# A change to a kernel

A Trainium2 kernel in Tile for eight cores. Each change is traced through the code before it is run; then its result is given, and at the end why.

## The inputs

From the reference program:

~~~python
kernel_name = 'mk_prb_d1_jaxref_r4_92c536'
~~~

The reference program's inputs, by name, type and shape, before any split over the cores:

~~~text
L0_attn_x: bfloat16 [4, 1024, 256]
L0_attn_W_qkv: bfloat16 [256, 768]
L0_attn_b_qkv: bfloat16 [768]
L0_attn_W_out: bfloat16 [256, 256]
L0_attn_b_out: bfloat16 [256]
L0_ffn_w_gate: bfloat16 [16, 256]
L0_ffn_w1_e: bfloat16 [16, 128, 256]
L0_ffn_w3_e: bfloat16 [16, 128, 256]
L0_ffn_w2_e: bfloat16 [16, 256, 128]
L0_ffn_w1_s: bfloat16 [256, 256]
L0_ffn_w3_s: bfloat16 [256, 256]
L0_ffn_w2_s: bfloat16 [256, 256]
~~~

## The kernel

This version passes the check below.

~~~python
import contextlib
import numpy as np
import ml_dtypes
import concourse.bass as bass
import concourse.tile as tile
from concourse import mybir
AF = mybir.ActivationFunctionType
OP = mybir.AluOpType
BF = mybir.dt.bfloat16
F32 = mybir.dt.float32
I32 = mybir.dt.int32
AX = mybir.AxisListType
ET = mybir.EngineType
C0 = 54.0
BMAX = 128.0
MMAX = 10.0
def input_shard_spec():
    return {"L0_attn_x": (("core_a", "core_b"), None, None)}
NCB = 128 + 4 * 128 + 8 + 64
def _tables():
    bf = ml_dtypes.bfloat16
    cb = np.zeros((128, NCB), np.float32)
    cb[:, :128] = np.eye(128)
    for gg in range(2):
        for j in range(4):
            for r in range(16):
                src = 16 * (4 * gg + j)
                cb[src + r, 128 + gg * 256 + 32 * j + r] = 1.0
                rot, sg = (r + 8, -1.0) if r < 8 else (r - 8, 1.0)
                cb[src + rot, 128 + gg * 256 + 128 + 32 * j + r] = sg
                cb[src + r, 640 + 4 * gg + j] = 1.0
                for hg in range(2):
                    g = 2 * hg + gg
                    cb[32 * j + r, 648 + g * 16 + 4 * g + j] = 1.0
    cf = np.zeros((128, 32), np.float32)
    for b in range(4):
        cf[:, 16 + 4 * b : 16 + 5 * b] = 1.0
    for v in range(4):
        cf[32 * v : 32 * v + 32, v % 2] = 1.0
        cf[32 * v : 32 * v + 32, 2 + v % 2] = -1.0
        cf[32 * v + 16, 4] = -4.0 * C0
        cf[32 * v + 16, 5] = 1.0
    inv = 1.0 / 10000.0 ** (np.arange(0, 16, 2, dtype=np.float64) / 16)
    ang = np.arange(1024)[None, :] * inv[:, None]
    cos, sin = np.cos(ang), np.sin(ang)
    tb = np.zeros((128, 2, 1024), np.float32)
    for p in range(128):
        tb[p, 0] = cos[p % 8]
        tb[p, 1] = sin[p % 8]
    return cb.astype(bf), cf, tb.astype(bf)
def kernel(tc: tile.TileContext, ins: dict, outs: list) -> None:
    nc = tc.nc
    cb_np, cf_np, tb_np = _tables()
    cb_d = nc.inline_tensor(cb_np, name="cbt")
    cf_d = nc.inline_tensor(cf_np, name="cft")
    tb_d = nc.inline_tensor(tb_np, name="ropet")
    x2 = ins["L0_attn_x"][0]
    wqkv, bqkv = ins["L0_attn_W_qkv"], ins["L0_attn_b_qkv"]
    wout, bout = ins["L0_attn_W_out"], ins["L0_attn_b_out"]
    wg = ins["L0_ffn_w_gate"]
    w1e, w3e, w2e = ins["L0_ffn_w1_e"], ins["L0_ffn_w3_e"], ins["L0_ffn_w2_e"]
    w1s, w3s, w2s = ins["L0_ffn_w1_s"], ins["L0_ffn_w3_s"], ins["L0_ffn_w2_s"]
    out = outs[0]
    with contextlib.ExitStack() as es:
        cp = es.enter_context(tc.sbuf_pool(name="const", bufs=1))
        wk = es.enter_context(tc.sbuf_pool(name="work", bufs=3))
        pp = es.enter_context(tc.psum_pool(name="ps", bufs=2))
        dp = es.enter_context(tc.tile_pool(name="dram", bufs=1, space=bass.MemoryType.DRAM))
        BUFS = {"s": 2, "g": 1, "u": 1, "a0": 1, "a1": 1}
        def ps(shape, dtype, tag, name):
            return pp.tile(shape, dtype, tag=tag, bufs=BUFS[tag], name=name)
        xt = cp.tile([128, 8, 256], BF, name="xt")
        cb = cp.tile([128, NCB], BF, name="cb")
        brow = cp.tile([6, 128], BF, name="brow")
        cf = cp.tile([128, 32], F32, name="cf")
        wn = cp.tile([128, 2, 768], BF, name="wn")
        tb = cp.tile([128, 2, 1024], BF, name="tb")
        bor = cp.tile([1, 256], BF, name="bor")
        wo = cp.tile([128, 2, 256], BF, name="wo")
        w1T = cp.tile([128, 2, 18 * 128], BF, name="w1T")
        w3T = cp.tile([128, 2, 18 * 128], BF, name="w3T")
        wx = cp.tile([128, 2, 18 * 128], BF, name="wx")
        w2T = cp.tile([128, 18, 256], BF, name="w2T")
        wgT = cp.tile([128, 2, 16], BF, name="wgT")
        xrT = cp.tile([128, 2, 512], BF, name="xrT")
        tq = cp.tile([128, 2, 512], BF, name="tq")
        xo = cp.tile([128, 4, 256], BF, name="xo")
        ones = cp.tile([128, 128], BF, name="ones")
        warm = cp.tile([128, 1], F32, name="warm")
        epst = cp.tile([128, 1], F32, name="epst")
        zb = cp.tile([128, 512], BF, name="zb")
        w1f = w1e[:, :, :].rearrange("e f h -> (e f) h")
        w3f = w3e[:, :, :].rearrange("e f h -> (e f) h")
        w2f = w2e[:, :, :].rearrange("e h f -> (e h) f")
        mv = cp.tile([128, 8, 2], F32, name="mv")
        rstd = cp.tile([128, 8], F32, name="rstd")
        nmr = cp.tile([128, 8], F32, name="nmr")
        xn = cp.tile([128, 8, 256], BF, name="xn")
        mhalf = cp.tile([128, 4], F32, name="mhalf")
        def root(b):
            sl = slice(4 * b, 4 * b + 4)
            nc.vector.tensor_scalar(out=rstd[:, sl], in0=mv[:, sl, 1], scalar1=1e-5, scalar2=None, op0=OP.add)
            nc.gpsimd.tensor_tensor(out=rstd[:, sl], in0=rstd[:, sl], in1=mhalf[:], op=OP.pow)
        def norm(b, tiles):
            sl = slice(4 * b, 4 * b + 4)
            nc.vector.scalar_tensor_tensor(out=nmr[:, sl], in0=mv[:, sl, 0], scalar=-1.0, in1=rstd[:, sl], op0=OP.mult, op1=OP.mult)
            for i in tiles:
                nc.vector.tensor_scalar(
                    out=xn[:, i, :], in0=xt[:, i, :], scalar1=rstd[:, i : i + 1], scalar2=nmr[:, i : i + 1],
                    op0=OP.mult, op1=OP.add,
                )
        def norm_act(tiles):
            for i in tiles:
                nc.scalar.activation(out=xn[:, i, :], in_=xt[:, i, :], func=AF.Identity, scale=rstd[:, i : i + 1], bias=nmr[:, i : i + 1])
        with tc.manual_schedule(engines={ET.SP, ET.Activation, ET.Pool, ET.DVE}):
            for b in range(4):
                eng = (nc.sync, nc.scalar)[b % 2]
                eng.dma_start(out=xt[:, 2 * b : 2 * b + 2, :], in_=x2[b * 256 : (b + 1) * 256, :].rearrange("(t p) c -> p t c", p=128))
            nc.gpsimd.dma_start(out=cb[:], in_=cb_d[:, :])
            nc.gpsimd.dma_start(out=brow[:], in_=bqkv[:].rearrange("(o n) -> o n", n=128))
            nc.scalar.dma_start(out=cf[:], in_=cf_d[:, :])
            nc.scalar.dma_start(out=wn[:], in_=wqkv[:, :].rearrange("(k p) n -> p k n", p=128))
            nc.scalar.dma_start(out=tb[:], in_=tb_d[:, :, :])
            nc.scalar.dma_start(out=wo[:], in_=wout[:, :].rearrange("(k p) n -> p k n", p=128))
            nc.scalar.dma_start(out=bor[:], in_=bout[:].rearrange("(o n) -> o n", o=1))
            nc.vector.memset(epst[:], 0.0)
            nc.vector.memset(mhalf[:], -0.5)
            nc.vector.memset(zb[:], 0.0)
            nc.vector.memset(ones[:], 1.0)
            nc.scalar.activation(out=warm[:], in_=epst[:], func=AF.Tanh)
            pid = nc.partition_id()
            half = pid % 2
            own = half * 512
            nc.gpsimd.dma_start(out=tq[:], in_=tb_d[:, :, bass.ds(own, 512)])
            st = cp.tile([128, 8, 6], F32, name="st")
            for i in range(8):
                nc.vector.bn_stats(out=st[:, i, :], in_=xt[:, i, :])
                if i > 0:
                    nc.vector.bn_aggr(out=mv[:, i - 1, :], in_=st[:, i - 1, :])
                if i == 4:
                    root(0)
            nc.vector.bn_aggr(out=mv[:, 7, :], in_=st[:, 7, :])
            root(1)
            nc.gpsimd.dma_start(out=xo[:], in_=x2[bass.ds(own, 512), :].rearrange("(t p) c -> p t c", p=128))
            nc.sync.dma_start_transpose(out=xrT[:], in_=x2[bass.ds(own, 512), :])
            nc.sync.dma_start_transpose(out=wgT[:], in_=wg[:, :])
            nc.sync.dma_start_transpose(out=w1T[:, :, 2048:2304], in_=w1s[:, :])
            nc.sync.dma_start_transpose(out=w3T[:, :, 2048:2304], in_=w3s[:, :])
            nc.sync.dma_start_transpose(out=w2T[:, 16:18, :], in_=w2s[:, :])
            def swap(c0, c1):
                nc.sync.dma_start(out=wx[0:64, :, c0:c1], in_=w1T[64:128, :, c0:c1])
                nc.sync.dma_start(out=wx[64:128, :, c0:c1], in_=w3T[0:64, :, c0:c1])
            for q in range(4):
                nc.sync.dma_start_transpose(out=w1T[:, :, q * 512 : (q + 1) * 512], in_=w1f[q * 512 : (q + 1) * 512, :])
                nc.sync.dma_start_transpose(out=w3T[:, :, q * 512 : (q + 1) * 512], in_=w3f[q * 512 : (q + 1) * 512, :])
                if q == 0:
                    swap(2048, 2304)
                nc.sync.dma_start_transpose(
                    out=w2T[:, q * 4 : (q + 1) * 4, :].rearrange("p e h -> p (e h)").rearrange("p (o n) -> p o n", o=1),
                    in_=w2f[q * 1024 : (q + 1) * 1024, :],
                )
                if q > 0:
                    swap(q * 512 - 512, q * 512)
            swap(1536, 2048)
        ident = cb[:, 0:128]
        bm8 = cb[:, 640:648]
        def sel(gg, s):
            return cb[:, 128 + gg * 256 + s * 128 : 256 + gg * 256 + s * 128]
        acc = [ps([128, 512], F32, f"a{r}", f"acc{r}") for r in range(2)]
        for r in range(2):
            nc.tensor.matmul(acc[r][:], lhsT=zb[64 * r : 64 * r + 64, 0:128], rhs=zb[64 * r : 64 * r + 64, :], start=True, stop=True)
        xnT = cp.tile([128, 2, 1024], BF, name="xnT")
        bcol = cp.tile([128, 8], F32, name="bcol")
        xoT = cp.tile([128, 2, 512], BF, name="xoT")
        xs = cp.tile([128, 2, 512], BF, name="xs")
        def warmup(k):
            for i in range(k):
                nc.tensor.matmul(acc[i % 2][:], lhsT=zb[:, 0:128], rhs=zb[:], start=True, stop=True)
        def tpose(b):
            for k in range(2):
                pt = ps([128, 512], BF, "gu"[k], "pt")
                for i in range(4):
                    nc.tensor.transpose(pt[:, i * 128 : (i + 1) * 128], xn[:, 4 * b + i, k * 128 : (k + 1) * 128], ident)
                if b == 1:
                    nc.vector.tensor_copy(out=xnT[:, k, b * 512 : (b + 1) * 512], in_=pt[:])
                else:
                    nc.scalar.copy(out=xnT[:, k, b * 512 : (b + 1) * 512], in_=pt[:])
        Qz = cp.tile([128, 4, 2, 512], BF, name="Qz")
        Kf = cp.tile([128, 4, 1024], BF, name="Kf")
        sq = [cp.tile([128, 1536], BF, name=f"sq{h}") for h in range(2)]
        ksum = cp.tile([128, 4, 2], F32, name="ksum")
        mq = cp.tile([16, 4], F32, name="mq")
        kqb = [cp.tile([128, 1536], BF, name=f"kqb{h}") for h in range(2)]
        kr = [cp.tile([128, 2, 1024], BF, name=f"kr{h}") for h in range(2)]
        qr = [cp.tile([128, 2, 512], BF, name=f"qr{h}") for h in range(2)]
        Qf = [cp.tile([128, 512], BF, name=f"Qf{g}") for g in range(4)]
        def kproj(hg, hf, dst):
            for k in range(2):
                nc.tensor.matmul(dst, lhsT=wn[:, k, 256 + hg * 128 : 384 + hg * 128], rhs=xnT[:, k, hf * 512 : (hf + 1) * 512], start=(k == 0), stop=(k == 1))
        def qproj(hg, dst):
            for k in range(2):
                nc.tensor.matmul(dst, lhsT=wn[:, k, hg * 128 : (hg + 1) * 128], rhs=xoT[:, k, :], start=(k == 0), stop=(k == 1))
        def kbias(hg, hf, src):
            nc.scalar.activation(out=kqb[hg][:, 512 + hf * 512 : 1024 + hf * 512], in_=src, func=AF.Identity, bias=bcol[:, 2 + hg : 3 + hg])
        def qbias(hg, cs, src):
            nc.scalar.activation(out=kqb[hg][:, cs], in_=src[:, cs], func=AF.Identity, bias=bcol[:, hg : hg + 1])
        def krope(hg, hf):
            hs = slice(hf * 512, hf * 512 + 512)
            nc.vector.tensor_tensor(out=kr[hg][:, :, hs], in0=kqb[hg][:, 512 + hf * 512 : 1024 + hf * 512].unsqueeze(1).to_broadcast([128, 2, 512]), in1=tb[:, :, hs], op=OP.mult)
        def qrope(hg, cs):
            nc.vector.tensor_tensor(out=qr[hg][:, :, cs], in0=kqb[hg][:, cs].unsqueeze(1).to_broadcast([128, 2, cs.stop - cs.start]), in1=tq[:, :, cs], op=OP.mult)
        def ksel(hg, hf, dsts):
            for s in range(2):
                for gg in range(2):
                    rs = slice(64 * gg, 64 * gg + 64)
                    nc.tensor.matmul(dsts[gg], lhsT=sel(gg, s)[rs], rhs=kr[hg][rs, s, hf * 512 : hf * 512 + 512], start=(s == 0), stop=(s == 1))
        def qsel(hg, cs, dsts):
            for s in range(2):
                for gg in range(2):
                    rs = slice(64 * gg, 64 * gg + 64)
                    nc.tensor.matmul(dsts[gg][:, cs], lhsT=sel(gg, s)[rs], rhs=qr[hg][rs, s, cs], start=(s == 0), stop=(s == 1))
        def kfin(g, hf, src):
            nc.scalar.activation(out=Kf[:, g, hf * 512 : hf * 512 + 512], in_=src, func=AF.Identity, bias=cf[:, 5:6], accum_out=ksum[:, g, hf : hf + 1])
        def qfin(g, cs, src):
            nc.vector.tensor_scalar(out=Qf[g][:, cs], in0=src[:, cs], scalar1=cf[:, 4:5], scalar2=None, op0=OP.add)
        def mask(g, cs, eng=nc.vector):
            for jj in range(2):
                eng.tensor_scalar(out=Qz[:, g, jj, cs], in0=Qf[g][:, cs], scalar1=cf[:, jj : jj + 1], scalar2=None, op0=OP.mult)
        def squares(hg):
            nc.gpsimd.tensor_tensor(out=sq[hg][:], in0=kqb[hg][:], in1=kqb[hg][:], op=OP.mult)
        def guard_a():
            pn = ps([128, 12, 16], F32, "g", "pn")
            for hg in range(2):
                for i in range(12):
                    nc.tensor.matmul(pn[:, i, hg * 8 : hg * 8 + 8], lhsT=sq[hg][:, i * 128 : (i + 1) * 128], rhs=bm8, start=True, stop=True)
            mx = cp.tile([128, 2, 16], BF, name="mx")
            nc.vector.tensor_reduce(out=mx[:, 0, :], in_=pn[:, 0:4, :].rearrange("p t h -> p h t"), axis=AX.X, op=OP.max)
            nc.vector.tensor_reduce(out=mx[:, 1, :], in_=pn[:, 4:12, :].rearrange("p t h -> p h t"), axis=AX.X, op=OP.max)
            ks2 = cp.tile([128, 4], BF, name="ks2")
            kss = cp.tile([128, 4], F32, name="kss")
            nc.vector.tensor_tensor(out=kss[:], in0=ksum[:, :, 0], in1=ksum[:, :, 1], op=OP.add)
            nc.vector.tensor_scalar(out=kss[:], in0=kss[:], scalar1=BMAX / MMAX / 1024.0, scalar2=None, op0=OP.mult)
            nc.vector.tensor_tensor(out=ks2[:], in0=kss[:], in1=kss[:], op=OP.mult)
            return mx, ks2
        def guard_b(mx, ks2):
            pnt = ps([16, 512], BF, "u", "pnt")
            for s in range(2):
                nc.tensor.transpose(pnt[:, s * 128 : s * 128 + 128], mx[:, s, :], ident)
            pkb = ps([16, 8], F32, "g", "pkb")
            for g in range(4):
                nc.tensor.matmul(pkb[:, 0:1], lhsT=cb[:, 648 + g * 16 : 664 + g * 16], rhs=ks2[:, g : g + 1], start=(g == 0), stop=(g == 3))
            nc.vector.tensor_reduce(out=mq[:, 0:2], in_=pnt[:, 0:256].rearrange("p (s n) -> p s n", s=2), axis=AX.X, op=OP.max)
            nc.vector.tensor_tensor(out=mq[:, 2:3], in0=mq[:, 1:2], in1=pkb[:, 0:1], op=OP.max)
            nc.vector.tensor_tensor(out=mq[:, 3:4], in0=mq[:, 0:1], in1=mq[:, 2:3], op=OP.mult)
            fl = cp.tile([16, 1], BF, name="fl")
            nc.vector.tensor_scalar(out=fl[:], in0=mq[:, 3:4], scalar1=(4.0 * BMAX) ** 2, scalar2=None, op0=OP.is_lt)
            return fl
        fi = cp.tile([1, 1], I32, name="fi")
        def guard_c(fl):
            pf = ps([1, 8], F32, "u", "pf")
            nc.tensor.matmul(pf[:, 0:1], lhsT=fl[:], rhs=ones[0:16, 0:1], start=True, stop=True)
            nc.vector.tensor_copy(out=fi[:], in_=pf[:, 0:1])
        def true_max():
            idf = wk.tile([128, 128], F32, name="idf", bufs=1)
            nc.vector.tensor_copy(out=idf[:], in_=ident)
            M = wk.tile([128, 4, 128], F32, name="M", bufs=1)
            nc.vector.memset(M[:], 0.0)
            Kl, Ql = Kf[:].rearrange("p g k -> p (g k)"), Qz[:].rearrange("p g j q -> p (g j q)")
            with tc.For_i(0, 4) as g:
                kg, qg = sq[0][:, 0:1024], sq[1][:, 0:1024]
                nc.vector.tensor_copy(out=kg, in_=Kl[:, bass.ds(g * 1024, 1024)])
                nc.vector.tensor_copy(out=qg, in_=Ql[:, bass.ds(g * 1024, 1024)])
                for j in range(4):
                    rs = slice(64 * (j // 2), 64 * (j // 2) + 64)
                    for qt in range(4):
                        sp = ps([128, 2, 512], F32, "s", "sp")
                        for hf in range(2):
                            nc.tensor.matmul(
                                sp[:, hf, :], lhsT=qg[rs, j % 2 * 512 + qt * 128 : j % 2 * 512 + qt * 128 + 128],
                                rhs=kg[rs, hf * 512 : hf * 512 + 512], start=True, stop=True,
                            )
                        nc.vector.tensor_reduce(out=M[:, qt, 32 * j + 16 : 32 * j + 17], in_=sp[:].rearrange("p a b -> p (a b)"), axis=AX.X, op=OP.max)
                MT = ps([128, 512], F32, "g", "MT")
                for qt in range(4):
                    nc.tensor.transpose(MT[:, qt * 128 : (qt + 1) * 128], M[:, qt, :], idf[:])
                for jj in range(2):
                    qd = Ql[:, bass.ds(g * 1024 + jj * 512, 512)]
                    nc.vector.scalar_tensor_tensor(out=qd, in0=MT[:], scalar=cf[:, 2 + jj : 3 + jj], in1=qd, op0=OP.mult, op1=OP.add)
        def again(w, n):
            Kl, Vl = Kf[:].rearrange("p g k -> p (g k)"), Va[:].rearrange("p t h d -> p (t h d)")
            for r in range(2):
                nc.tensor.matmul(acc[r][:], lhsT=zb[64 * r : 64 * r + 64, 0:128], rhs=zb[64 * r : 64 * r + 64, :], start=True, stop=True)
            with tc.For_i(0, n) as kt:
                s = ps([128, 2, 512], F32, "s", "s")
                kg = wk.tile([128, 128], BF, name="kg1", bufs=2)
                vg = wk.tile([128, 68], BF, name="vg", bufs=2)
                nc.vector.tensor_copy(out=kg[:], in_=Kl[:, bass.ds(kt * 128 + w * 1024, 128)])
                nc.vector.tensor_copy(out=vg[:], in_=Vl[:, bass.ds(kt * 272 + w * 68, 68)])
                for r in range(2):
                    rs = slice(64 * r, 64 * r + 64)
                    nc.tensor.matmul(s[:, r, :], lhsT=kg[rs, :], rhs=Qz[rs, w, :, 0:256], start=True, stop=True)
                p = kr[0][:, 0, :]
                nc.scalar.activation(out=p, in_=s[:].rearrange("p a b -> p (a b)"), func=AF.Exp, scale=0.25)
                for b in range(8):
                    o = 256 + b * 17
                    for r in range(2):
                        rs = slice(64 * r, 64 * r + 64)
                        nc.tensor.matmul(
                            acc[r][:, o : o + 17], lhsT=p[rs, b * 128 : (b + 1) * 128],
                            rhs=vg[rs, b // 2 * 17 : b // 2 * 17 + 17], start=False, stop=True, skip_group_check=True,
                        )
        cbc = [cp.tile([128, 4, 2, 16, 32], BF, name=f"cbc{c}") for c in range(2)]
        def gate():
            pg = ps([128, 128], F32, "u", "pg")
            for i in range(4):
                for k in range(2):
                    nc.tensor.matmul(pg[:, i * 16 : (i + 1) * 16], lhsT=xrT[:, k, i * 128 : (i + 1) * 128], rhs=wgT[:, k, :], start=(k == 0), stop=(k == 1))
            for k in range(2):
                nc.tensor.matmul(pg[:, 64:80], lhsT=ones[:], rhs=wgT[:, k, :], start=(k == 0), stop=(k == 1))
            yield
            V, G = nc.vector, nc.gpsimd
            pgs = cp.tile([128, 5, 16], F32, name="pgs")
            V.tensor_copy(out=pgs[:], in_=pg[:, 0:80].rearrange("p (t e) -> p t e", e=16))
            yield
            mo = cp.tile([128, 4, 2], F32, name="mo")
            nc.vector.tensor_copy(out=mo[:], in_=mv[:, bass.ds(half * 4, 4), :])
            yield
            ro = cp.tile([128, 4], F32, name="ro")
            nc.vector.tensor_copy(out=ro[:], in_=rstd[:, bass.ds(half * 4, 4)])
            yield
            lg = cp.tile([128, 4, 16], F32, name="lg")
            V.tensor_tensor(out=lg[:], in0=pgs[:, 4:5, :].to_broadcast([128, 4, 16]), in1=mo[:, :, 0:1].to_broadcast([128, 4, 16]), op=OP.mult)
            yield
            V.tensor_tensor(out=lg[:], in0=pgs[:, 0:4, :], in1=lg[:], op=OP.subtract)
            yield
            V.tensor_tensor(out=lg[:], in0=lg[:], in1=ro[:].unsqueeze(2).to_broadcast([128, 4, 16]), op=OP.mult)
            yield
            nc.scalar.activation(out=lg[:], in_=lg[:], func=AF.Tanh, scale=0.5)
            yield
            sc = cp.tile([128, 4, 4, 4], F32, name="sc")
            scf = sc[:].rearrange("p t g e -> p (t g e)")
            V.tensor_scalar(out=scf, in0=lg[:].rearrange("p t e -> p (t e)"), scalar1=0.5, scalar2=0.5, op0=OP.mult, op1=OP.add)
            yield
            s2 = scf.rearrange("p (n a b) -> p n a b", a=2, b=2)
            hi = cp.tile([128, 16, 2], F32, name="hi")
            lo = cp.tile([128, 16, 2], F32, name="lo")
            V.tensor_tensor(out=hi[:], in0=s2[:, :, :, 0], in1=s2[:, :, :, 1], op=OP.max)
            yield
            V.tensor_tensor(out=lo[:], in0=s2[:, :, :, 0], in1=s2[:, :, :, 1], op=OP.min)
            yield
            V.tensor_tensor(out=lo[:], in0=hi[:], in1=lo[:], op=OP.add)
            yield
            gs = cp.tile([128, 4, 4], F32, name="gs")
            gsf = gs[:].rearrange("p t g -> p (t g)")
            gt1 = cp.tile([128, 16], F32, name="gt1")
            V.tensor_tensor(out=gt1[:], in0=lo[:, :, 0], in1=lo[:, :, 1], op=OP.max)
            yield
            V.tensor_tensor(out=gsf, in0=hi[:, :, 0], in1=hi[:, :, 1], op=OP.add)
            yield
            V.tensor_tensor(out=gsf, in0=gsf, in1=gt1[:], op=OP.max)
            yield
            rk = cp.tile([128, 4, 4], F32, name="rk")
            gtc = cp.tile([128, 4, 4, 4], F32, name="gtc")
            eqc = cp.tile([128, 4, 4, 4], F32, name="eqc")
            ga, gb = gs[:].unsqueeze(2).to_broadcast([128, 4, 4, 4]), gs[:].unsqueeze(3).to_broadcast([128, 4, 4, 4])
            V.tensor_tensor(out=gtc[:], in0=ga, in1=gb, op=OP.is_gt)
            yield
            V.tensor_tensor(out=eqc[:], in0=ga, in1=gb, op=OP.is_equal)
            yield
            V.tensor_tensor(out=eqc[:], in0=eqc[:], in1=cf[:, 16:32].rearrange("p (b a) -> p b a", a=4).unsqueeze(1).to_broadcast([128, 4, 4, 4]), op=OP.mult)
            yield
            V.tensor_tensor(out=gtc[:], in0=gtc[:], in1=eqc[:], op=OP.add)
            yield
            V.tensor_reduce(out=rk[:], in_=gtc[:], axis=AX.X, op=OP.add)
            yield
            al = cp.tile([128, 4, 4], F32, name="al")
            V.tensor_scalar(out=al[:], in0=rk[:], scalar1=1.5, scalar2=None, op0=OP.is_lt)
            yield
            mk = cp.tile([128, 4, 16], F32, name="mk")
            V.scalar_tensor_tensor(
                out=mk[:].rearrange("p t (g e) -> p t g e", e=4), in0=sc[:], scalar=1.0,
                in1=al[:].unsqueeze(3).to_broadcast([128, 4, 4, 4]), op0=OP.add, op1=OP.mult,
            )
            yield
            m8 = cp.tile([128, 4, 8], F32, name="m8")
            rep = cp.tile([128, 4, 16], F32, name="rep")
            for i in range(4):
                V.max(out=m8[:, i, :], in_=mk[:, i, :])
                yield
            V.memset(m8[:, :, 4:8], -4.0)
            yield
            for i in range(4):
                V.match_replace(out=rep[:, i, :], in_to_replace=m8[:, i, :], in_values=mk[:, i, :], imm_value=-2.0)
                yield
            cw = cp.tile([128, 4, 16], F32, name="cw")
            V.scalar_tensor_tensor(out=cw[:], in0=rep[:], scalar=-2.0, in1=sc[:].rearrange("p t g e -> p t (g e)"), op0=OP.is_equal, op1=OP.mult)
            yield
            ws = cp.tile([128, 4], F32, name="ws")
            V.tensor_reduce(out=ws[:], in_=cw[:], axis=AX.X, op=OP.add)
            yield
            V.tensor_scalar(out=ws[:], in0=ws[:], scalar1=1e-6, scalar2=2.0, op0=OP.add, op1=OP.mult)
            yield
            V.reciprocal(out=ws[:], in_=ws[:])
            yield
            cwb = cp.tile([128, 4, 16], BF, name="cwb")
            V.tensor_tensor(out=cwb[:], in0=cw[:], in1=ws[:].unsqueeze(2).to_broadcast([128, 4, 16]), op=OP.mult)
            yield
            cT = cp.tile([128, 2, 32], BF, name="cT")
            V.transpose(out=cT[:].rearrange("p c k -> p (c k)"), in_=cwb[:].rearrange("p t e -> p (t e)"))
            yield
            cd = dp.tile([2, 128, 32], BF, name="cd")
            G.dma_start(out=cd[:].rearrange("c r k -> r c k"), in_=cT[:])
            for c in range(2):
                G.dma_start(
                    out=cbc[c][:].rearrange("p a t e k -> p (a t e k)"),
                    in_=cd[c].rearrange("r k -> (r k)").rearrange("(o n) -> o n", o=1).to_broadcast([128, 4096]),
                )
        gate_ops = gate()
        def adv(k):
            for _ in range(k):
                next(gate_ops, None)
        Va = cp.tile([128, 8, 16, 17], BF, name="Va")
        nc.gpsimd.memset(Va[:, :, :, 16:17], 1.0)
        def vproj(i, tag):
            pv_ = ps([128, 2, 256], F32, tag, "pv_")
            for a in range(2):
                for k in range(2):
                    nc.tensor.matmul(pv_[:, a, :], lhsT=xnT[:, k, (i + a) * 128 : (i + a + 1) * 128], rhs=wn[:, k, 512:768], start=(k == 0), stop=(k == 1))
            nc.vector.tensor_copy(out=Va[:, i : i + 2, :, 0:16], in_=pv_[:].rearrange("p a (h d) -> p a h d", d=16))
        xres = cp.tile([128, 4, 256], F32, name="xres")
        bvT = cp.tile([128, 2, 128], BF, name="bvT")
        def bvt():
            for k in range(2):
                nc.vector.tensor_scalar(out=bvT[:, k, :], in0=ones[:], scalar1=bcol[:, 4 + k : 5 + k], scalar2=None, op0=OP.mult)
        def residual():
            pbo = ps([128, 256], F32, "u", "pbo")
            for k in range(2):
                nc.tensor.matmul(pbo[:], lhsT=bvT[:, k, :], rhs=wo[:, k, :], start=(k == 0), stop=False)
            nc.tensor.matmul(pbo[:], lhsT=ones[0:1, :], rhs=bor[0:1, :], start=False, stop=True)
            brd = cp.tile([128, 256], F32, name="brd")
            nc.scalar.copy(out=brd[:], in_=pbo[:])
            for i in range(4):
                nc.gpsimd.tensor_tensor(out=xres[:, i, :], in0=xo[:, i, :], in1=brd[:], op=OP.add)
        def gu_mm(gp, up, e, a, ts):
            for kk in range(4):
                for r, dst in ((0, gp), (1, up)):
                    src, w = (xoT, (w1T, w3T)[r]) if kk % 2 == r else (xs, wx)
                    rs = slice(64 * r, 64 * r + 64)
                    nc.tensor.matmul(dst[:, a, :], lhsT=w[rs, kk // 2, e * 128 : (e + 1) * 128], rhs=src[rs, kk // 2, ts], start=(kk == 0), stop=(kk == 3))
        def silu_u(gp, up, out_, shape, comb):
            uc = wk.tile(shape, BF, name="uc")
            if comb is None:
                nc.vector.tensor_scalar(out=uc[:], in0=up[:], scalar1=0.5, scalar2=None, op0=OP.mult)
            else:
                nc.vector.tensor_tensor(
                    out=uc[:].rearrange("p e (a k) -> p a e k", k=32), in0=up[:].rearrange("p e (a k) -> p a e k", k=32), in1=comb, op=OP.mult
                )
            t = wk.tile(shape, BF, name="t")
            nc.scalar.activation(out=t[:], in_=gp[:], func=AF.Tanh, scale=0.5)
            gc = wk.tile(shape, BF, name="gc")
            nc.vector.tensor_tensor(out=gc[:], in0=gp[:], in1=uc[:], op=OP.mult)
            nc.vector.scalar_tensor_tensor(out=out_, in0=t[:], scalar=1.0, in1=gc[:], op0=OP.add, op1=OP.mult)
        fresh = [True, True]
        ytile = [None]
        def y_mm(h, a, ts, e):
            for r in range(2):
                rs = slice(64 * r, 64 * r + 64)
                nc.tensor.matmul(acc[r][:, 0:256], lhsT=h[rs, a, ts], rhs=w2T[rs, e, :], start=fresh[r], stop=True, skip_group_check=True)
                fresh[r] = False
        hsh = [cp.tile([128, 2, 256], BF, name=f"hsh{c}") for c in range(2)]
        class Shared:
            def __init__(self, c):
                self.c = c
            def first(self):
                self.gp = ps([128, 2, 256], F32, "g", "gps")
                self.up = ps([128, 2, 256], F32, "u", "ups")
                gu_mm(self.gp, self.up, 16, 0, slice(self.c * 256, (self.c + 1) * 256))
            def second(self):
                gu_mm(self.gp, self.up, 17, 1, slice(self.c * 256, (self.c + 1) * 256))
            def act(self):
                silu_u(self.gp, self.up, hsh[self.c][:], [128, 2, 256], None)
            def third(self):
                pass
        class Group:
            def __init__(self, n):
                self.t, self.q = n // 4, n % 4
                self.ts = slice(self.t * 128, self.t * 128 + 128)
            def first(self):
                self.gp = ps([128, 4, 128], F32, "g", "gp")
                self.up = ps([128, 4, 128], F32, "u", "up")
                for a in range(2):
                    gu_mm(self.gp, self.up, 4 * self.q + a, a, self.ts)
            def second(self):
                for a in range(2, 4):
                    gu_mm(self.gp, self.up, 4 * self.q + a, a, self.ts)
            def act(self):
                self.h = wk.tile([128, 4, 128], BF, name="h", bufs=8)
                silu_u(self.gp, self.up, self.h[:], [128, 4, 128], cbc[self.t // 2][:, :, self.t % 2, 4 * self.q : 4 * self.q + 4, :])
            def third(self):
                assert ytile[0] in (None, self.t)
                ytile[0] = self.t
                if self.q == 0:
                    for a in range(2):
                        y_mm(hsh[self.t // 2], a, slice((self.t % 2) * 128, (self.t % 2) * 128 + 128), 16 + a)
                for a in range(4):
                    y_mm(self.h, a, slice(0, 128), 4 * self.q + a)
        chunks = [(0, 2), (2, 1), (3, 1)]
        mine = [cp.tile([128, nq, 256], BF, name=f"mine{c}") for c, (_, nq) in enumerate(chunks)]
        every = [cp.tile([128, 8, nq * 256], BF, name=f"every{c}") for c, (_, nq) in enumerate(chunks)]
        on = [cp.tile([128, nq, 256], BF, name=f"on{c}") for c, (_, nq) in enumerate(chunks)]
        its = [(c, w, kt) for c, (_, nq) in enumerate(chunks) for w in range(2 * nq) for kt in range(8)]
        ptile = {}
        def scores(n):
            c, w, kt = its[n]
            q0, nq = chunks[c]
            ng = 2 // nq
            s = ps([128, 2, 512], F32, "s", "s")
            for i in range(ng):
                g = w * ng + i
                for r in range(2):
                    rs = slice(64 * r, 64 * r + 64)
                    nc.tensor.matmul(
                        s[:, r, i * 256 : i * 256 + 512 // ng], lhsT=Kf[rs, g, kt * 128 : (kt + 1) * 128],
                        rhs=Qz[rs, g, :, q0 * 128 : (q0 + nq) * 128], start=True, stop=True,
                    )
            return s
        def exps(n, s, p=None):
            p = wk.tile([128, 1024], BF, name="p", bufs=8) if p is None else p
            nc.scalar.activation(out=p[:], in_=s[:].rearrange("p a b -> p (a b)"), func=AF.Exp, scale=0.25)
            ptile[n] = p
        def pvs(n):
            c, w, kt = its[n]
            nq = chunks[c][1]
            p = ptile.pop(n)
            for b in range(8):
                if nq == 2:
                    head, slot = 4 * w + b // 2, b
                else:
                    slot = 4 * (b // 2 % 2) + 2 * (b // 4) + b % 2
                    head = 8 * w + slot
                o = 256 + slot * 17
                for r in range(2):
                    rs = slice(64 * r, 64 * r + 64)
                    nc.tensor.matmul(acc[r][:, o : o + 17], lhsT=p[rs, b * 128 : (b + 1) * 128], rhs=Va[rs, kt, head, :], start=fresh[r], stop=True, skip_group_check=True)
                    fresh[r] = False
            if kt == 7:
                evac(c, w, n == 63)
        def evac(c, w, last):
            nq = chunks[c][1]
            pa = wk.tile([128, 392], F32, name="pa", bufs=2)
            lo = 0 if ytile[0] is not None and not last else 256
            nc.vector.tensor_copy(out=pa[:, lo:], in_=acc[0][:, lo:392])
            nc.vector.tensor_tensor(out=pa[:, lo:], in0=acc[1][:, lo:392], in1=pa[:, lo:], op=OP.add)
            po_ = pa[:, 256:392].rearrange("p (j q d) -> p j q d", j=8 // nq, q=nq)
            rl = wk.tile([128, 8 // nq, nq], F32, name="rl")
            nc.vector.reciprocal(out=rl[:], in_=po_[:, :, :, 16])
            wd = 128 // nq
            for q in range(nq):
                nc.vector.tensor_tensor(
                    out=on[c][:, q, w * wd : (w + 1) * wd].rearrange("p (j d) -> p j d", d=16), in0=po_[:, :, q, 0:16],
                    in1=rl[:, :, q : q + 1].to_broadcast([128, 8 // nq, 16]), op=OP.mult,
                )
            if ytile[0] is not None and not last:
                yx = xres[:, ytile[0], :]
                nc.gpsimd.tensor_tensor(out=yx, in0=pa[:, 0:256], in1=yx, op=OP.add)
                ytile[0] = None
            fresh[:] = [True, True]
        oTs = [cp.tile([128, 2, nq, 128], BF, name=f"oT{c}") for c, (_, nq) in enumerate(chunks)]
        def out_t(c, ks, tag):
            nq = chunks[c][1]
            pt2 = ps([128, len(ks), nq, 128], BF, tag, "pt2")
            for i, k in enumerate(ks):
                for q in range(nq):
                    nc.tensor.transpose(pt2[:, i, q, :], on[c][:, q, k * 128 : (k + 1) * 128], ident)
            return pt2
        def out_c(c, ks, pt2):
            nc.vector.tensor_copy(out=oTs[c][:, ks[0] : ks[-1] + 1], in_=pt2[:])
        def out_mm(c, ks, po):
            for q in range(chunks[c][1]):
                for k in ks:
                    nc.tensor.matmul(po[:, q, :], lhsT=oTs[c][:, k, q, :], rhs=wo[:, k, :], start=(k == 0), stop=(k == 1))
        def out_add(c, po):
            q0, nq = chunks[c]
            nc.vector.tensor_tensor(out=mine[c][:], in0=po[:], in1=xres[:, q0 : q0 + nq, :], op=OP.add)
        def out_a(c):
            out_c(c, (0, 1), out_t(c, (0, 1), "u"))
        def out_b(c):
            po = ps([128, chunks[c][1], 256], F32, "u", "po")
            out_mm(c, (0, 1), po)
            out_add(c, po)
            send(c)
        def send(c):
            q0, nq = chunks[c]
            with tc.collective(replica_groups=[list(range(8))], shared_outs=[every[c][:]], sems=1) as cc:
                (recv,) = cc.sems
                inc = cc.remote_dma_broadcast_einops(every[c][:], mine[c][:].rearrange("p q f -> p (q f)"), remote_sem=recv, repeat="R p f -> S p R f")
                cc.wait_inc(recv, inc, acquire=[every[c][:]])
            ov = out[:, :, :].rearrange("b t f -> (b t) f").rearrange("(r q p) f -> p r q f", r=8, q=4)
            for q in range(nq):
                nc.sync.dma_start(out=ov[:, :, q0 + q, :], in_=every[c][:, :, q * 256 : (q + 1) * 256])
        C0s, C1s, ALL = slice(0, 256), slice(256, 512), slice(0, 512)
        with tc.manual_schedule(engines={ET.PE, ET.Activation, ET.DVE}):
            warmup(14)
            pb = ps([128, 8], BF, "s", "pb")
            nc.tensor.transpose(pb[:, 0:6], brow[:], ident[0:6, 0:6])
            nc.vector.tensor_copy(out=bcol[:, 0:6], in_=pb[:, 0:6])
            bvt()
            norm(0, range(0, 4))
            norm(1, range(4, 6))
            norm_act(range(6, 8))
            tpose(0)
            warmup(2)
            tpose(1)
            warmup(1)
            pk = ps([128, 2, 512], F32, "s", "pk")
            kproj(0, 0, pk[:, 0, :])
            kbias(0, 0, pk[:, 0, :])
            nc.vector.tensor_copy(out=xoT[:], in_=xnT[:, :, bass.ds(own, 512)])
            pq = ps([128, 512], F32, "g", "pq")
            qproj(0, pq[:])
            kproj(0, 1, pk[:, 1, :])
            qbias(0, C0s, pq)
            kbias(0, 1, pk[:, 1, :])
            krope(0, 0)
            qrope(0, C0s)
            krope(0, 1)
            qbias(0, C1s, pq)
            warmup(2)
            nc.gpsimd.dma_start(out=xs[0:64], in_=xoT[64:128])
            nc.gpsimd.dma_start(out=xs[64:128], in_=xoT[0:64])
            adv(2)
            pk0 = ps([128, 2, 512], F32, "s", "pk0")
            pqs = [ps([128, 512], F32, "gu"[gg], "pqs") for gg in range(2)]
            ksel(0, 0, [pk0[:, 0, :], acc[0][:]])
            qsel(0, C0s, pqs)
            ksel(0, 1, [pk0[:, 1, :], acc[1][:]])
            kfin(0, 0, pk0[:, 0, :])
            qfin(0, C0s, pqs[0])
            mask(0, C0s)
            kfin(0, 1, pk0[:, 1, :])
            qrope(0, C1s)
            qsel(0, C1s, pqs)
        groups = [Shared(0), Shared(1)] + [Group(n) for n in range(16)]
        start = [5, 10] + [14 + int(m * 2.93) for m in range(16)]
        ready = [None, None, 19, 20, 22, 27, 35, 36, 37, 38, 43, 44, 46, 51, 59, 60, 61, 62]
        at = {}
        for m, gr in enumerate(groups):
            at.setdefault(start[m], []).append((gr.first, 1))
            at.setdefault(start[m], []).append((gr.second, 1))
            at.setdefault(start[m], []).append((gr.act, 2))
            if ready[m] is not None:
                at.setdefault(ready[m], []).append((gr.third, 1))
            if m in (3, 9, 13):
                f = lambda c={3: 0, 9: 1, 13: 2}[m], gr=gr: nc.gpsimd.tensor_copy(out=every[c][:, 0, 0:4], in_=gr.h[:, 0, 0:4])
                at[ready[m]].append((f, 1))
        def later(n, f, ph=3):
            at.setdefault(n, []).append((f, ph))
        later(33, lambda: out_a(0))
        later(42, lambda: out_b(0))
        later(51, lambda: out_a(1))
        later(59, lambda: out_b(1))
        def q_rest():
            qfin(0, C1s, pqs[0])
            qfin(1, ALL, pqs[1])
            mask(1, ALL, nc.gpsimd)
            mask(0, C1s)
            squares(0)
            adv(5)
        def k1_in():
            for hf in range(2):
                kfin(1, hf, acc[hf][:])
        def v_in(i):
            vproj(i, "g")
            adv(1 if i == 0 else 3)
            vproj(i + 2, "u")
            adv(0 if i == 0 else 3)
        def k_in():
            for hf in range(2):
                t = ps([128, 512], F32, "gu"[hf], "pk")
                kproj(1, hf, t[:])
                kbias(1, hf, t[:])
                adv(4)
                krope(1, hf)
        def q_in():
            t = ps([128, 512], F32, "g", "pq")
            qproj(1, t[:])
            qbias(1, ALL, t)
            residual()
            adv(5)
            qrope(1, ALL)
            adv(4)
            squares(1)
        def k_sel(hf):
            ts = [ps([128, 512], F32, "gu"[gg], "pks") for gg in range(2)]
            ksel(1, hf, [t[:] for t in ts])
            for gg in range(2):
                kfin(2 + gg, hf, ts[gg][:])
            adv(8)
        def q_sel():
            ts = [ps([128, 512], F32, "gu"[gg], "pqs") for gg in range(2)]
            qsel(1, ALL, ts)
            for gg in range(2):
                qfin(2 + gg, ALL, ts[gg])
                adv(2)
            mask(3, ALL, nc.gpsimd)
            mask(2, ALL)
            adv(2)
        later(0, k1_in, 1)
        later(0, q_rest)
        later(1, lambda: v_in(0))
        later(2, lambda: v_in(4))
        later(5, lambda: adv(100))
        later(3, k_in)
        later(4, q_in)
        later(7, lambda: k_sel(0))
        later(8, lambda: k_sel(1))
        later(9, q_sel)
        gd = []
        later(12, lambda: gd.append(guard_a()))
        later(12, lambda: adv(100))
        later(13, lambda: gd.append(guard_b(*gd[0])))
        later(13, lambda: guard_c(gd[1]))
        def step(n, sn):
            fs = at.get(n, [])
            end, late = n > 0 and n % 8 == 0, n % 8 < 3 and n > 2
            if end:
                if n == 64:
                    out_c(2, (0,), out_t(2, (0,), "g"))
                    po2.append(ps([128, 1, 256], F32, "u", "po"))
                    out_mm(2, (0,), po2[0])
                pvs(n - 1)
            if n + 1 < 64 and sn is None:
                sn = scores(n + 1)
            for ph in range(4):
                for f, k in fs:
                    if k == ph:
                        f()
                if ph == 0 and n >= 1 and not late:
                    while len(ptile) > 1 + (n < 4):
                        pvs(min(ptile))
                if ph == 1 and n + 1 < 64:
                    exps(n + 1, sn)
            if late and n % 8 == 2:
                while len(ptile) > 2:
                    pvs(min(ptile))
        def fallback(w):
            keep = dict(ptile)
            assert sorted(keep) == [w - 2, w - 1]
            good = nc.values_load(fi[0:1, 0:1], engines=[ET.PE, ET.Activation, ET.DVE, ET.Pool, ET.SP], min_val=0, max_val=16)
            with tc.If(good < 16, preferred_fallthrough_block=False):
                true_max()
                again(0, 8)
                evac(0, 0, False)
                again(1, w - 10)
                for n in (w - 2, w - 1):
                    exps(n, scores(n), keep[n])
                fresh[:] = [False, False]
            ptile.update(keep)
        W = 15
        po2 = []
        with tc.manual_schedule(engines={ET.PE, ET.Activation, ET.DVE}):
            exps(0, scores(0))
            for n in range(W):
                step(n, None)
        fallback(W + 1)
        with tc.manual_schedule(engines={ET.PE, ET.Activation}):
            for n in range(W, 65):
                step(n, None)
            pt2 = out_t(2, (1,), "g")
            yx = xres[:, 3, :]
            nc.vector.tensor_tensor(out=yx, in0=acc[0][:, 0:256], in1=yx, op=OP.add)
            out_c(2, (1,), pt2)
            nc.vector.tensor_tensor(out=yx, in0=acc[1][:, 0:256], in1=yx, op=OP.add)
            out_mm(2, (1,), po2[0])
            out_add(2, po2[0])
            send(2)
~~~

## The check

Each version is built for the chip and then run in the instruction-level simulator with its race detector on. The run must end, and the outputs must be finite and agree with the reference within bounds. A version can fail by a data race, a semaphore race, a deadlock, NaN or inf, wrong values, a read of memory that it has not written, or a refusal by the build. The simulator fills memory that was never written with NaN and refuses most reads of bytes that still belong to an earlier tile. Tile gives a tile its slot at its first write; tiles of one tag take their slots in the order in which the code first writes them, while other ready work may be reordered; a deadlock over slots is found when the kernel is built.

## Change 1, to the kernel above

~~~diff
--- before.py
+++ after.py
@@ -229,7 +229,7 @@
         def squares(hg):
             nc.gpsimd.tensor_tensor(out=sq[hg][:], in0=kqb[hg][:], in1=kqb[hg][:], op=OP.mult)
         def guard_a():
-            pn = ps([128, 12, 16], F32, "g", "pn")
+            pn = ps([128, 12, 16], F32, "u", "pn")
             for hg in range(2):
                 for i in range(12):
                     nc.tensor.matmul(pn[:, i, hg * 8 : hg * 8 + 8], lhsT=sq[hg][:, i * 128 : (i + 1) * 128], rhs=bm8, start=True, stop=True)
@@ -640,25 +640,28 @@
             kfin(0, 1, pk0[:, 1, :])
             qrope(0, C1s)
             qsel(0, C1s, pqs)
-        groups = [Shared(0), Shared(1)] + [Group(n) for n in range(16)]
-        start = [5, 10] + [14 + int(m * 2.93) for m in range(16)]
-        ready = [None, None, 19, 20, 22, 27, 35, 36, 37, 38, 43, 44, 46, 51, 59, 60, 61, 62]
+        groups = [Group(n) for n in range(16)]
+        start = [14 + int(2.75 * u) for u in range(17)]
+        shared_start = {0: 10, 1: start.pop(8)}
+        ready = [18, 20, 23, 26, 34, 35, 37, 38, 43, 45, 47, 51, 58, 59, 60, 62]
         at = {}
-        for m, gr in enumerate(groups):
-            at.setdefault(start[m], []).append((gr.first, 1))
-            at.setdefault(start[m], []).append((gr.second, 1))
-            at.setdefault(start[m], []).append((gr.act, 2))
-            if ready[m] is not None:
-                at.setdefault(ready[m], []).append((gr.third, 1))
-            if m in (3, 9, 13):
-                f = lambda c={3: 0, 9: 1, 13: 2}[m], gr=gr: nc.gpsimd.tensor_copy(out=every[c][:, 0, 0:4], in_=gr.h[:, 0, 0:4])
-                at[ready[m]].append((f, 1))
         def later(n, f, ph=3):
             at.setdefault(n, []).append((f, ph))
-        later(33, lambda: out_a(0))
-        later(42, lambda: out_b(0))
+        def ffn(gr, n):
+            later(n, gr.first, 1)
+            later(n + 1, gr.second, 1)
+            later(n + 1, gr.act, 2)
+        for c in range(2):
+            ffn(Shared(c), shared_start[c])
+        for m, gr in enumerate(groups):
+            ffn(gr, start[m])
+            later(ready[m], gr.third, 1)
+            if m in (1, 7, 11):
+                later(ready[m], lambda c={1: 0, 7: 1, 11: 2}[m], gr=gr: nc.gpsimd.tensor_copy(out=every[c][:, 0, 0:4], in_=gr.h[:, 0, 0:4]), 1)
+        later(35, lambda: out_a(0))
+        later(43, lambda: out_b(0))
         later(51, lambda: out_a(1))
-        later(59, lambda: out_b(1))
+        later(57, lambda: out_b(1))
         def q_rest():
             qfin(0, C1s, pqs[0])
             qfin(1, ALL, pqs[1])
@@ -712,14 +715,20 @@
         later(5, lambda: adv(100))
         later(3, k_in)
         later(4, q_in)
-        later(7, lambda: k_sel(0))
-        later(8, lambda: k_sel(1))
-        later(9, q_sel)
+        later(6, lambda: k_sel(0))
+        later(7, lambda: k_sel(1))
+        later(8, q_sel)
         gd = []
         later(12, lambda: gd.append(guard_a()))
-        later(12, lambda: adv(100))
         later(13, lambda: gd.append(guard_b(*gd[0])))
         later(13, lambda: guard_c(gd[1]))
+        def filler(k):
+            for i in range(k):
+                for r in range(2):
+                    rs = slice(64 * r, 64 * r + 64)
+                    nc.tensor.matmul(acc[r][:, 392:512], lhsT=zb[rs, 0:128], rhs=zb[rs, 0:120], start=False, stop=True, skip_group_check=True)
+        for n in range(2, 14):
+            later(n, lambda: filler(6), 0)
         def step(n, sn):
             fs = at.get(n, [])
             end, late = n > 0 and n % 8 == 0, n % 8 < 3 and n > 2
~~~

### Trace

1. The diff, hunk by hunk.
 - `guard_a`: `pn` moves from tag "g" to tag "u"; both tags have one buffer.
 - Schedule: the list becomes 16 groups. `Shared(0)` starts at 10 and `Shared(1)` at the popped value. `ffn` puts `first` at n and `second` and `act` at n + 1. `ready`, the `every` touches and `out_a`/`out_b` get new steps.
 - `k_sel`/`q_sel` move from 7, 8, 9 to 6, 7, 8, and the `adv(100)` at 12 goes.
 - `filler(6)` is added in phase 0 of steps 2 to 13, writing `acc[r][:, 392:512]`.

2. `pn` on "u". At step 12 `guard_a` writes `pn`, 12·16 F32 = 768 bytes per partition, inside one 2 KiB bank. `Shared(0)` holds "g" and "u" from step 10 phase 1 to step 11 phase 2, so both are free. At step 13 `pnt` ("u") follows the two reductions of `pn`, which were written at step 12. `pkb` ("g") has no rival, and `pf` ("u") follows the read of `pnt`. These tags close in code order.

3. Start numbers. 14 + int(2.75u) gives 14, 16, 19, 22, 25, 27, 30, 33, 36, 38, 41, 44, 47, 49, 52, 55, 58. `start.pop(8)` removes 36, given to `Shared(1)`. Group `act` steps are 15, 17, 20, 23, 26, 28, 31, 34, 39, 42, 45, 48, 50, 53, 56, 59.

4. Is each `h` ready for its `third`? The ready steps 18, 20, 23, 26 / 34, 35, 37, 38 / 43, 45, 47, 51 / 58, 59, 60, 62 all come after the acts. `hsh[1]` is written at 37 and read from 43. For `ytile`, evacuations fall at 24, 32, 40, 48 and 56. Tile 0 uses 18–23 and then 26, tile 1 uses 34–38, tile 2 uses 43–47 and 51, and tile 3 uses 58–62. No window mixes two values, so the assert holds. At step 26 `fresh` is True from step 24's `evac`, so the first y matmul clears the bits and the later PV matmuls overwrite. That agrees with the PSUM page of the Trainium skill: `first_mm` clears bits over the whole bank in the quadrants written, and unmarked matmuls overwrite where the bit is clear.

5. Output calls against the groups now spanning two steps. `out_a(0)` at 35 falls between 33–34 and 36–37. `out_b(0)` at 43 falls between 41–42 and 44–45. `out_a(1)` at 51 falls between 49–50 and 52–53. `out_b(1)` at 57 falls between 55–56 and 58–59. Step 64 is after 59. For data, `on[0]` is complete at 32, `xres` rows 0 and 1 at 40, `on[1]` at 48 and row 2 at 56, each before its reader.

6. Selection and gate. `krope(1, ...)` is at step 3 and `qrope(1, ALL)` at step 4, before `k_sel` at 6, 7 and `q_sel` at 8. Score n = 16 is the first to need g = 2, so the producers come first. `later(5, lambda: adv(100))` already exhausts the generator, so the removed call at 12 issued nothing still needed.

7. `filler`: could it spoil `acc`? Its operands are 64 rows of `zb`, with a 128-column stationary and 120 moving columns, giving [128, 120] at 392:512. `evac` reads up to 392 and y/PV write 0:392, so no read result changes. `k1_in` reads all 512 columns at step 0, before the first filler at step 2. At step 2 the filler precedes `pvs(0)`, whose `start=True` still overwrites. At steps 8–10 the filler after `evac` adds zero, then the next `pvs` starts fresh. The columns were written earlier by `warmup` and `ksel`. In `filler`, row tiles remain tied to separate accumulators. Closed.

8. A group across `fallback`. The prefix is `for n in range(W)` with W = 15, so its last step is 14. Does something started there end later? Yes: group 0's `first` runs at step 14 phase 1 and allocates `gp` on "g" and `up` on "u", writing slices a = 0, 1. Its `second` (a = 2, 3) and `act` are registered at 15. The printed order is step 14, then `fallback(W + 1)`, then step 15. In the old code `first`, `second` and `act` of the group starting at 14 were all in step 14, so "g" had its last reader before the fallback.

9. What does the fallback allocate? `keep` is [14, 15], so the assert passes. Inside `tc.If(good < 16, ...)`, `true_max` does `MT = ps([128, 512], F32, "g", "MT")`, then transposes into it. Tag "g" has `BUFS["g"]` = 1. The slot belongs to `gp` until its last accessor, which is `silu_u`'s `nc.vector.tensor_tensor(out=gc[:], in0=gp[:], ...)` at step 15 (the Tanh reads it too). So `MT`'s first write needs step 15's readers to finish.

10. Can step 15 run before the conditional? The conditional is scheduled as a discrete unit. PE is under manual schedule afterwards, and step 15 begins with `scores(16)`, whose `rhs` is `Qz`; `true_max` writes `Qz` through `qd`. Hence `scores(16)` follows the If, and `second`, after it on PE in phase 1, follows too. `gp`'s release waits for `second` and `act`, which wait for the If, which needs `MT`, which needs `gp`'s slot. The If is compiled even when the flag leaves it untaken, so the data cannot hide the cycle.

11. Could `up` add to it? The fallback uses "s", "g" and `acc`, never "u"; only "g" closes the loop. "s" has two buffers, and score 15's reader `exps(15)` is issued in step 14, so those slots can be released.

12. Weighing: the schedule, filler and tag move close on their readers. The one certain fault is group 0 straddling the fallback with the sole "g" buffer. It needs no run-time condition and is met while slots are assigned at build, so a slot deadlock is forecast.

Verdict before the run: it deadlocks (chance of passing: 4 in 100).

### Result

The version deadlocked.

~~~text
concourse.bass_interp.DeadlockException: Deadlock detected!
Tile MT_1160 (needed by I-1077, BassTileConditionalBlock from kernel.py::759) is waiting for a slot of tag 'g' of pool 'ps' (bufs=1); all of that tag's slots are held by gp_1042.
If the tiles on a line above must be live at the same time, raise bufs= for their tag or give some of them another tag.
Core 0, ins I-1261, InstMatmult from kernel.py::522 deadlocked waiting for instruction I-1166, InstTensorScalarPtr from kernel.py::288 to complete in instruction I-1261
Core 0, ins I-1261, InstMatmult from kernel.py::522 deadlocked waiting for instruction I-1165, InstTensorScalarPtr from kernel.py::288 to complete in instruction I-1261
Core 0, ins I-1261, InstMatmult from kernel.py::522 deadlocked waiting for instruction I-1255, InstMatmult from kernel.py::522 to start in instruction I-1261
Core 0, ins I-1262, InstMatmult from kernel.py::522 deadlocked waiting for instruction I-1261, InstMatmult from kernel.py::522 to start in instruction I-1262
Core 0, ins I-1263, InstMatmult from kernel.py::544 deadlocked waiting for instruction I-1253, InstActivation from kernel.py::529 to complete in instruction I-1263
Core 0, ins I-1263, InstMatmult from kernel.py::544 deadlocked waiting for instruction I-1206, InstTensorCopy from kernel.py::552 to complete in instruction I-1263
Core 0, ins I-1263, InstMatmult from kernel.py::544 deadlocked waiting f
~~~

## Trying a fix

Steps 8 to 10 of the trace found this fault. `MT_1160`, needed by I-1077, waits for the one "g" slot, held by `gp_1042`: group 0 is half done at `fallback`. The message is cut after that. Closing group 0 before the conditional can be done with `W = 16`, which also keeps `ffn`'s split.

~~~diff
--- before.py
+++ after.py
@@ -766,5 +766,5 @@
                 fresh[:] = [False, False]
             ptile.update(keep)
-        W = 15
+        W = 16
         po2 = []
         with tc.manual_schedule(engines={ET.PE, ET.Activation, ET.DVE}):
~~~

Step 15 now precedes the conditional, so `gp` and `up` have their last readers there, and group 1 starts at 16, after it. Step 15 leaves scores 15 and 16, as `fallback(17)` asserts; `again(1, 7)` rebuilds 8 to 14, and `pvs(15)` follows at step 16. Score 16 needs g = 2, ready since step 8. No tile is added. The risk left is a fault in the filler or the new schedule that the deadlock hid. Chance of passing: 88 in 100.

The patched version passed the check.

The run confirms that the deadlock is gone and that it hid no second fault from the check; the patched version was not run on a chip. The patch cures the fault for the check, because group 0 now closes before the conditional. It gives up the earlier fallback point: step 15 falls under the manual DVE order, and `again(1, 7)` rebuilds one score more. `MT` on "s" may be another place to mend. No run tested the filler alone.

## Why change 1 failed

The deciding rule comes from `BUFS` and the message: tiles of a tag that are live together need a buffer each, and a conditional, scheduled as one unit, needs its slots before it can be placed. In the passing kernel group 0's `first`, `second` and `act` all ran in step 14, so the last reader of its `gp` came before the fallback.

On a chip. The build stops while the instructions are being ordered, so no program exists and nothing reaches a chip.

The trace in hindsight. The forecast was right, and by the real cause: steps 8 to 10 decided it.

One false detail: step 1 says that the `every` touches and `out_a`/`out_b` get new steps. The touches stay at 20, 38 and 51, because the new `ready[1]`, `ready[7]` and `ready[11]` equal the old `ready[3]`, `ready[9]` and `ready[13]`, and `out_a(1)` stays at 51. The forecast does not rest on it.

The patched version keeps every hunk of the change and passes, which settles the filler and schedule doubts for the check.

To carry over. When a schedule change splits a tile's writes and reads over two steps, check whether a conditional block between them allocates the same tag, and whether that tag has a buffer to spare.
